# A change to a kernel

A Trainium2 kernel in raw Bass. Each change is traced through the code before it is run; then its result is given, and at the end why.

## The inputs

The reference program's inputs, by name, type and shape:

~~~text
r_dense_features: float32 [2048, 128]
ids: int32 [2048, 26]
tbl_0: float32 [1250, 128]
tbl_1: float32 [12500, 128]
tbl_2: float32 [1250, 128]
tbl_3: float32 [1250, 128]
tbl_4: float32 [125000, 128]
tbl_5: float32 [1250, 128]
tbl_6: float32 [1000, 128]
tbl_7: float32 [1000, 128]
tbl_8: float32 [1250, 128]
tbl_9: float32 [1000, 128]
tbl_10: float32 [12500, 128]
tbl_11: float32 [12500, 128]
tbl_12: float32 [1000, 128]
tbl_13: float32 [1250, 128]
tbl_14: float32 [1000, 128]
tbl_15: float32 [1000, 128]
tbl_16: float32 [1250, 128]
tbl_17: float32 [1000, 128]
tbl_18: float32 [1000, 128]
tbl_19: float32 [1250, 128]
tbl_20: float32 [1000, 128]
tbl_21: float32 [1000, 128]
tbl_22: float32 [12500, 128]
tbl_23: float32 [1250, 128]
tbl_24: float32 [12500, 128]
tbl_25: float32 [12500, 128]
W_top1: float32 [479, 512]
b_top1: float32 [512]
W_top2: float32 [512, 256]
b_top2: float32 [256]
W_top3: float32 [256, 1]
~~~

## The kernel

This version passes the check below. Parts that the changes do not touch are left out, as marked.

~~~python
import concourse.bass as bass
from concourse import mybir
from contextlib import ExitStack
BATCH = 2048
DIM = 128
TABLE_ROWS = [1250, 12500, 1250, 1250, 125000, 1250, 1000, 1000, 1250, 1000, 12500, 12500, 1000,
              1250, 1000, 1000, 1250, 1000, 1000, 1250, 1000, 1000, 12500, 1250, 12500, 12500]
N_TABLES = len(TABLE_ROWS)
FEATURES = N_TABLES + 1
HIDDEN1 = 512
HIDDEN2 = 256
TILE = 128
N_TILES = BATCH // TILE
SLOTS = 2
GROUPS = N_TILES // SLOTS
# ... lines 16 to 22 stand in the diff
N_RESIDENT = min(ONEHOTS)
GATHERED_TABLES = TABLE_ORDER[:N_TABLES - N_RESIDENT]
N_GATHERED = len(GATHERED_TABLES)
SPLIT = 1 + N_TABLES - N_ONEHOT
# ... lines 27 to 32 stand in the diff
PER_BANK = 512 // TILE
BATCHES = [[min(PER_BANK, N_TABLES - x - i) for i in range(0, N_TABLES - x, PER_BANK)] for x in ONEHOTS]
BATCH_SIZES = [size for q in range(GROUPS) for b in range(SLOTS) for size in BATCHES[q]]
EMB_SLOTS = 6
PACK = 4
GMM = TILE // PACK
CHUNK = 8
CHUNKS = GMM // CHUNK
PAIR_G = FEATURES - 1
HALVES = 2
PER_HALF = PACK // HALVES
ROWS = 128 // HALVES
# ... lines 45 to 51 stand in the diff
BLOCK = 3
PAIR_KT = 3
BLOCKS = [(0, 0, 0), (12, 0, 78), (24, 0, 120),
# ... lines 55 to 61 left out
M1 = HIDDEN1 // 128
M2 = HIDDEN2 // 128
# ... lines 64 to 68 left out
    i, j = sorted((place[f], place[g + 1]))
    return i * (2 * FEATURES - i - 1) // 2 + j - i - 1
def first_table(q):
# ... lines 72 to 77 stand in the diff
    slot = n % EMB_SLOTS
    return slot, sum(BATCH_SIZES[k] for k in range(slot, n + 1, EMB_SLOTS))
def bank_uses(bank, n):
    return len(range(bank, n, 2))
def batches_after(q, i):
    n = len(BATCHES[q])
    return [k for k in range(n) if max(0, ONEHOTS[q] - 1 - n + k) == i]
def build(nc, dense_t, ids, ids_t, tables, w1, w2, b2, w3, scratch, out):
# ... lines 86 to 93 left out
    with ctx:
        def sb(name, shape, dt=fp32):
            return ctx.enter_context(nc.sbuf_tensor(name, shape, dt))
        def pb(name, shape):
            return ctx.enter_context(nc.psum_tensor(name, shape, fp32))
        def sem(name):
            return ctx.enter_context(nc.semaphore(name))
# ... lines 101 to 110 left out
        gram = sb("gram", [GRAM_ROWS, SLOTS, PER_HALF, PAIR_G, GMM])
        with ExitStack() as ctx2:
            last_gram = under("last_gram", [PAIR_G, PAIR_G, TILE])
        table_high = sb("table_high", [OH_PARTS, N_ONEHOT, OH_ROWS * DIM], fp32r)
        table_raw, table_low = over("table", [OH_PARTS, N_ONEHOT, OH_ROWS * DIM])
        row_id_int = sb("row_id_int", [128, OH_ROWS], i32)
        row_id = sb("row_id", [128, OH_ROWS])
        ident_r = sb("ident_r", [N_ONEHOT, N_ONEHOT], fp32r)
        x1 = sb("x1", [128, KT1, GCOLS])
        with nc.sbuf_tensor("ids_cast", [N_ONEHOT, GCOLS], fp32r) as ids_cast:
            pass
        x1_high = sb("x1_high", [128, KT1, GCOLS], fp32r)
        x1_low = sb("x1_low", [128, KT1, GCOLS], fp32r)
        h2 = sb("h2", [128, M2, GCOLS])
        h2_part = sb("h2_part", [128, GCOLS])
        h2_sum = sb("h2_sum", [128, GCOLS])
        ones = sb("ones", [128, 1])
        y = sb("y", [128, N_TILES])
        w1_high = sb("w1_high", [128, KT1, HIDDEN1], fp32r)
        w1_raw, w1_low = over("w1", [128, KT1, HIDDEN1])
        w2_high = sb("w2_high", [128, M1, HIDDEN2], fp32r)
        w2_raw, w2_low = over("w2", [128, M1, HIDDEN2])
# ... lines 133 to 150 stand in the diff
        dense_high = sem("dense_high")
        dense_low = sem("dense_low")
        vectors_loaded = sem("vectors_loaded")
# ... lines 154 to 157 left out
        ids_casted = sem("ids_casted")
        ids_spread = sem("ids_spread")
        setup_done = sem("setup_done")
        table_loaded = [sem(f"table_loaded{i}") for i in range(N_ONEHOT)]
# ... lines 162 to 167 left out
        onehot_made = sem("onehot_made")
        onehot_used = sem("onehot_used")
        products_copied = sem("products_copied")
# ... lines 171 to 173 left out
        gram_copied = sem("gram_copied")
        last_gram_copied = [sem(f"last_gram_copied{i}") for i in range(2)]
        gram_stored = [sem(f"gram_stored{b}") for b in range(SLOTS)]
# ... lines 177 to 182 left out
        h2_made = sem("h2_made")
        h2_copied = sem("h2_copied")
        h2_scaled = sem("h2_scaled")
# ... lines 186 to 188 left out
        last_x1_packed = [[sem(f"last_x1_packed{b}_{kt}") for kt in range(PAIR_KT)] for b in range(SLOTS)]
# ... lines 190 to 196 left out
        last_h2_copied = [sem(f"last_h2_copied{m}") for m in range(M2)]
        out_stored = sem("out_stored")
        def features(f, n, b=None):
            pairs = TILE // PER_HALF
# ... lines 201 to 209 stand in the diff
            src = ps_t[n % 2][:, 0:k * TILE]
            return features(1 + i * PER_BANK, k, b), src.rearrange("d (f m i) -> d f m i", f=k, i=PER_HALF)
        def tile_cols(b):
            return slice(b * TILE, (b + 1) * TILE)
        def gram_copy(b, c):
            n = b * CHUNKS + c
            src = ps_g[n % 2][0:GRAM_ROWS, :, 0:GRAM_M].rearrange("p k (g i) -> p i g k", i=PER_HALF)
            return gram[:, b, :, :, c * CHUNK:(c + 1) * CHUNK], src
        def last_gram_copy(c, s):
            at = s * GMM + c * CHUNK
            src = ps_g[c % 2][s * LAST_ROWS:s * LAST_ROWS + PAIR_G, :, 0:PAIR_G]
            return last_gram[:, :, at:at + CHUNK], src.rearrange("f k g -> f g k")
        def stored_block(q, b, j):
            at = b * TILE + j * GMM
            first, i = j // PER_HALF * ROWS, j % PER_HALF
            return scratch[q % 2, :, :, at:at + GMM], gram[first + i:first + GRAM_M:PER_HALF, b, i, :, :]
# ... lines 226 to 228 left out
        def last_block(f, kt, row):
            n, g = block_size(f)
            return x1[row:row + n * g, kt, tile_cols(1)], last_gram[f:f + n, f:PAIR_G, :]
# ... lines 232 to 247 stand in the diff
            return (ps_m[1][0:OH_PARTS, :], table_raw[:, table, part], table_high[:, table, part],
                    table_low[:, table, part])
        def late_weights(n):
            w, first, last = WEIGHT_PARTS[n]
            _, raw, high, low = weights[w]
            k = slice(first, last)
            return (ps_m[1][:, :].rearrange("p (k n) -> p k n", k=last - first), raw[:, k, :], high[:, k, :],
                    low[:, k, :])
        def group_ids(q, first, last):
            src = ids_t[q:q + 1, first * GCOLS:last * GCOLS].to_broadcast([128, (last - first) * GCOLS])
            return ids_by_table[:, first:last, :].rearrange("p i s -> p (i s)"), src
# ... lines 259 to 272 stand in the diff
                    sp.wait_ge(x1_packed, 16 * N_MOVES * (q - 1))
                for j in range(PACK):
                    sp.dma_start(*stored_block(q, b, j)).then_inc(gram_stored[b], 16)
            def pack_x1(q):
                if q > 0:
                    sp.wait_ge(x1_high_made, q)
                    sp.wait_ge(x1_low_made, q)
                for b in range(SLOTS):
                    sp.wait_ge(gram_stored[b], 16 * PACK * (q + 1))
                for move in BLOCKS:
                    sp.dma_start(*packed_block(q, slice(0, GCOLS), *move)).then_inc(x1_packed, 16)
            def load_dense(q):
                sp.wait_ge(dense_copied, q)
                sp.wait_ge(dense_high, q)
# ... lines 287 to 294 stand in the diff
                pack_x1(q)
            store_gram(LAST, 0)
            sp.wait_ge(x1_high_made, LAST)
            sp.wait_ge(x1_low_made, LAST)
            sp.wait_ge(gram_stored[0], 16 * PACK * GROUPS)
            for kt in range(PAIR_KT - 1):
                for move in KT_BLOCKS[kt]:
                    sp.dma_start(*packed_block(LAST, tile_cols(0), *move)).then_inc(last_x1_packed[0][kt], 16)
            sp.wait_ge(last_gram_copied[0], CHUNKS)
            sp.wait_ge(last_gram_copied[1], CHUNKS)
            for kt, move in ((0, KT_BLOCKS[0][1]), (0, KT_BLOCKS[0][2]), (1, KT_BLOCKS[1][1]), (2, KT_BLOCKS[2][2])):
                sp.dma_start(*last_block(*move)).then_inc(last_x1_packed[1][kt], 16)
            sp.wait_ge(y_copied, LAST)
            sp.dma_start(out_v, y[:, :]).then_inc(out_stored, 16)
            sp.wait_ge(out_stored, 16)
        @block.gpsimd
        def _(pool):
            pool.memset(ident[:, :], 0.0).then_inc(ident_ready, 1)
            pool.wait_ge(ident_ready, 1)
            pool.affine_select(out=ident[:, :], in_=ident[:, :], compare_op=ALU.not_equal, fill=1.0,
                               base=0, pattern=[[-1, 128]], channel_multiplier=1).then_inc(ident_ready, 1)
            pool.iota(row_id_int[:, :], pattern=[[1, OH_ROWS]], base=0, channel_multiplier=OH_ROWS)\
# ... lines 317 to 331 left out
            pool.wait_ge(x1_high_made, LAST)
            pool.wait_ge(x1_low_made, LAST)
            pool.wait_ge(gram_stored[0], 16 * PACK * GROUPS)
            for move in KT_BLOCKS[PAIR_KT - 1]:
                pool.dma_start(*packed_block(LAST, tile_cols(0), *move)).then_inc(last_x1_packed[0][PAIR_KT - 1], 16)
            pool.wait_ge(last_gram_copied[0], CHUNKS)
            pool.wait_ge(last_gram_copied[1], CHUNKS)
# ... lines 339 to 341 left out
        def _(pe):
            def spread_ids(i):
                table = table_of(0, i)
                nc.tensor.matmul(ps_m[i % 2][:, 0:GCOLS], ident_r[:, table:table + 1].to_broadcast([N_ONEHOT, 128]),
                                 ids_cast[:, :], start=True, stop=True).then_inc(ids_spread, 1)
# ... lines 347 to 365 stand in the diff
                for k in range(OH_ROWS):
                    dims = slice(k * DIM, (k + 1) * DIM)
                    if q == 0 and i < LATE_TABLES:
                        last = nc.tensor.matmul(onehot_rows(q, i, 1), table_raw[:, table, dims], rows[:, k, :].bitcast(fp32),
                                                start=(k == 0), stop=(k == OH_ROWS - 1))
                        continue
                    for part in (table_high, table_low):
                        last = nc.tensor.matmul(onehot_rows(q, i, 1), part[:, table, dims], rows[:, k, :],
                                                start=(k == 0 and part is table_high),
                                                stop=(k == OH_ROWS - 1 and part is table_low))
                last.then_inc(onehot_used, 1)
                if q == 0 and i + 3 < ONEHOTS[0]:
                    pe.wait_ge(onehot_made, n + 2)
                    spread_ids(i + 3)
            def transpose_batch(q, b, i):
                n = batch_at(q, b, i)
                slot, count = batch_slot(n)
                pe.wait_ge(gathered[slot], 16 * count)
                if n >= 2:
                    pe.wait_ge(bank_copied[n % 2], bank_uses(n % 2, n))
# ... lines 386 to 393 stand in the diff
            def features_ready(q, b):
                for bank in range(2):
                    pe.wait_ge(bank_copied[bank], bank_uses(bank, batch_at(q, b + 1)))
# ... lines 397 to 407 stand in the diff
                        m, rows = (first + k) * HALVES + h, slice(h * ROWS, h * ROWS + GRAM_M)
                        last = nc.tensor.matmul(ps_g[buffer][rows, k, 0:GRAM_M],
                                                featT[:, m, 0:PAIR_G, :].rearrange("d f i -> d (f i)"),
                                                featT[:, m, 1:FEATURES, :], start=True, stop=True)
                return last
            def last_gram_products(c):
                for k in range(CHUNK):
                    for j in range(PACK):
                        m, i = (GMM + c * CHUNK + k) * HALVES + j // PER_HALF, j % PER_HALF
                        rows = slice(j * LAST_ROWS, j * LAST_ROWS + PAIR_G)
                        last = nc.tensor.matmul(ps_g[c % 2][rows, k, 0:PAIR_G], featT[:, m, 0:PAIR_G, i],
# ... lines 419 to 427 stand in the diff
                    pe.wait_ge(last_gram_copied[0], c - 1)
                    pe.wait_ge(last_gram_copied[1], c - 1)
                else:
                    pe.wait_ge(gram_copied, SLOTS * CHUNKS * LAST + CHUNKS + c - 1)
                last_gram_products(c).then_inc(gram_made, 1)
            def split_products(out, w_high, w_low, x_high, x_low, first, final):
                nc.tensor.matmul(out, w_high, x_high, start=first, stop=False)
                nc.tensor.matmul(out, w_high, x_low, start=False, stop=False)
                return nc.tensor.matmul(out, w_low, x_high, start=False, stop=final)
            def x1_ready(u):
                pe.wait_ge(x1_high_made, u + 1)
                pe.wait_ge(x1_low_made, u + 1)
                pe.wait_ge(dense_high, u + 1)
                pe.wait_ge(dense_low, u + 1)
                if u == 0:
                    pe.wait_ge(late_low_made, N_LATE)
            def layer1(u, m):
                if m == 1 and u > 0:
                    pe.wait_ge(y_copied, u)
                if m >= 2:
                    pe.wait_ge(h1_low_made, M1 * u + m - 1)
                for kt in range(KT1):
                    n = KT_ROWS[kt]
                    w = slice(m * 128, (m + 1) * 128)
                    last = split_products(h_bank(m), w1_high[0:n, kt, w], w1_low[0:n, kt, w],
                                          x1_high[0:n, kt, :], x1_low[0:n, kt, :], kt == 0, kt == KT1 - 1)
                last.then_inc(h1_made, 1)
            def layer2(u):
                def products(m, kts):
                    w = slice(m * 128, (m + 1) * 128)
                    for kt in kts:
                        last = split_products(h_bank(m), w2_high[:, kt, w], w2_low[:, kt, w],
                                              h1_high[:, kt, :], h1_low[:, kt, :], kt == 0, kt == M1 - 1)
                    return last
                pe.wait_ge(h1_low_made, M1 * (u + 1) - 1)
                products(0, range(M1 - 1))
                pe.wait_ge(h1_low_made, M1 * (u + 1))
                products(1, range(M1 - 1))
                for m in range(M2):
                    products(m, [M1 - 1]).then_inc(h2_made, 1)
            def layer3(u):
                pe.wait_ge(h2_summed, u + 1)
                for b in range(SLOTS):
                    last = nc.tensor.matmul(ps_y[:, b:b + 1], h2_sum[:, tile_cols(b)], ones[:, :], start=True, stop=True)
                last.then_inc(y_made, 1)
            def last_layer1(kt):
                n = KT_ROWS[kt]
                for m in range(M1):
                    if kt == PAIR_KT and m >= 2:
                        pe.wait_ge(h2_copied, M2 * (LAST - 1) + m - 1)
                    w = slice(m * 128, (m + 1) * 128)
                    last = split_products(last_h1_banks[m], w1_high[0:n, kt, w], w1_low[0:n, kt, w],
                                          x1_high[0:n, kt, :], x1_low[0:n, kt, :], kt == PAIR_KT, kt == PAIR_KT - 1)
                    if kt == PAIR_KT - 1:
                        last.then_inc(last_h1_made, 1)
            def last_layer2():
                for kt in range(M1):
                    pe.wait_ge(last_h1_high, kt + 1)
                    pe.wait_ge(last_h1_low, kt + 1)
                    for m in range(M2):
                        w = slice(m * 128, (m + 1) * 128)
                        last = split_products(last_h2_banks[m], w2_high[:, kt, w], w2_low[:, kt, w],
                                              h1_high[:, kt, :], h1_low[:, kt, :], kt == 0, kt == M1 - 1)
                        if kt == M1 - 1:
                            last.then_inc(last_h2_made, 1)
            def last_layer3(kt):
                for b in range(SLOTS):
                    last = nc.tensor.matmul(last_y_banks[b][:, 1:2], h2[:, kt, tile_cols(b)], w3_sb[:, kt:kt + 1],
# ... lines 496 to 502 stand in the diff
                features_ready(q, 0)
                for c in range(CHUNKS):
                    gram_chunk(q, 0, c)
                transpose_batch(q, 1, 1)
            pe.wait_ge(ids_casted, 1)
            pe.wait_ge(setup_done, 3)
# ... lines 509 to 530 stand in the diff
            first_tile(LAST)
# ... lines 532 to 543 stand in the diff
            pe.wait_ge(last_gram_copied[0], CHUNKS)
            pe.wait_ge(last_gram_copied[1], CHUNKS)
            pe.wait_ge(h2_summed, LAST)
            for b in range(SLOTS):
                last = nc.tensor.matmul(last_y_banks[b][:, 0:1], h2_sum[:, tile_cols(b)], ones[:, :], start=True, stop=True)
            last.then_inc(y_made, 1)
# ... lines 550 to 554 left out
            for kt in range(M2):
                pe.wait_ge(last_h2_copied[kt], 1)
                last = last_layer3(kt)
            last.then_inc(y_made, 1)
# ... lines 559 to 581 stand in the diff
                    make_onehot(q, i)
            def copy_transposes(q, i):
                n = batch_at(q, 1, i)
                dve.wait_ge(transposed, n + 1)
                nc.vector.tensor_copy(*transposed_batch(q, 1, i)).then_inc(bank_copied[n % 2], 1)
            def copy_last_gram(c):
                dve.wait_ge(gram_made, SLOTS * CHUNKS * LAST + CHUNKS + c + 1)
                for s in range(PACK // 2, PACK):
                    last = nc.vector.tensor_copy(*last_gram_copy(c, s))
                last.then_inc(last_gram_copied[1], 1)
            def split_x1(q):
                dve.wait_ge(x1_high_made, q + 1)
                at = slice(0, 128), slice(0, PAIR_KT)
                nc.vector.tensor_sub(x1_low[at], x1[at], x1_high[at].bitcast(fp32)).then_inc(x1_low_made, 1)
            def split_dense(q):
                dve.wait_ge(dense_high, q + 1)
                nc.vector.tensor_sub(x1_low[:, PAIR_KT, :], x1[:, PAIR_KT, :],
                                     x1_high[:, PAIR_KT, :].bitcast(fp32)).then_inc(dense_low, 1)
            def split_h1(u, m):
                dve.wait_ge(h1_high_made, M1 * u + m + 1)
                nc.vector.scalar_tensor_tensor(
                    h1_low[:, m, :], h_bank(m), 0.0, h1_high[:, m, :].bitcast(fp32),
                    op0=ALU.max, op1=ALU.subtract).then_inc(h1_low_made, 1)
# ... lines 605 to 608 left out
            def sum_h2(u):
                dve.wait_ge(h2_scaled, u + 1)
                dve.wait_ge(y_made, u)
                nc.vector.scalar_tensor_tensor(h2_sum[:, :], h2[:, 1, :], w3_sb[:, 1:2], h2_part[:, :],
                                               op0=ALU.mult, op1=ALU.add).then_inc(h2_summed, 1)
            def split_late_table(n):
                dve.wait_ge(late_high_made, n + 1)
                bank, _, high, low = late_table(n)
                nc.vector.tensor_sub(low, bank, high.bitcast(fp32)).then_inc(late_low_made, 1)
            def split_weights(n):
                dve.wait_ge(late_high_made, 2 * LATE_TABLES + n + 1)
                bank, _, high, low = late_weights(n)
                nc.vector.tensor_sub(low, bank, high.bitcast(fp32)).then_inc(late_low_made, 1)
            def split_table(i):
                for h, part in enumerate(table_halves):
                    dve.wait_ge(table_in_bank[h], i + 1)
                    nc.vector.tensor_sub(table_low[:, i, part], table_banks[h],
                                         table_high[:, i, part].bitcast(fp32)).then_inc(table_low_made, 1)
# ... lines 627 to 631 left out
            nc.vector.tensor_copy(ident_r[:, :], ident[0:N_ONEHOT, 0:N_ONEHOT]).then_inc(setup_done, 1)
            dve.wait_ge(first_ids_loaded, 16)
            nc.vector.tensor_copy(ids_cast[:, :], ids_by_table[0:N_ONEHOT, 0, :]).then_inc(ids_casted, 1)
            dve.wait_ge(row_ids_cast, 1)
            make_onehots(0, 0, ONEHOT_BUFS + 1)
            for i in range(N_SPLIT):
                split_table(i)
                if ONEHOT_BUFS + 1 + i < N_ONEHOT:
# ... lines 640 to 663 stand in the diff
                    continue
                for m in range(M1):
                    split_h1(q - 1, m)
# ... lines 667 to 695 stand in the diff
            for m in range(M1):
                dve.wait_ge(last_h1_high, m + 1)
                nc.vector.scalar_tensor_tensor(
                    h1_low[:, m, :], last_h1_banks[m], 0.0, h1_high[:, m, :].bitcast(fp32),
                    op0=ALU.max, op1=ALU.subtract).then_inc(last_h1_low, 1)
            dve.wait_ge(y_made, LAST)
            dve.wait_ge(last_h2_made, 2)
            nc.vector.tensor_scalar(h2[:, 1, :], last_h2_banks[1], b2_sb[:, 1:2], 0.0, op0=ALU.add, op1=ALU.max)\
                .then_inc(last_h2_copied[1], 1)
        @block.scalar
        def _(act):
            act.dma_start(ids_by_table[0:N_ONEHOT, 0, :], ids_t[0:1, :].rearrange("o (i s) -> (o i) s", i=N_ONEHOT))\
                .then_inc(first_ids_loaded, 16)
            act.dma_start(x1[:, PAIR_KT, :], dense_t[:, 0:GCOLS]).then_inc(dense_loaded, 16)
            with nc.allow_non_contiguous_dma(reason="512 values, once"):
                act.dma_start(b2_sb[:, :], b2.rearrange("(m p) -> p m", p=128)).then_inc(vectors_loaded, 16)
                act.dma_start(w3_sb[:, :], w3.rearrange("(m p) o -> p (m o)", p=128)).then_inc(vectors_loaded, 16)
# ... lines 713 to 721 left out
            def copy_products(q, j):
                n = min(2, ONEHOTS[q] - 2 * j)
                act.wait_ge(onehot_used, ONEHOTS_AT[q] + 2 * j + n)
                nc.scalar.activation(
                    features(SPLIT + table_of(q, 2 * j), n),
                    onehot_rows(q, 2 * j, n).rearrange("d (f m i) -> d f m i", f=n, i=PER_HALF),
                    ACT.Copy).then_inc(products_copied, 1)
            def copy_transposes(q, i):
                n = batch_at(q, 0, i)
                act.wait_ge(transposed, n + 1)
                nc.scalar.activation(*transposed_batch(q, 0, i), ACT.Copy).then_inc(bank_copied[n % 2], 1)
            def split_late(n, bank, raw, high, _):
                if n == 0:
                    act.wait_ge(onehot_made, ONEHOTS[0])
# ... lines 736 to 739 left out
            def split_late_table(n):
                act.wait_ge(onehot_used, n // 2 + 1)
                split_late(n, *late_table(n))
            def split_weights(n):
                act.wait_ge(weights_loaded[WEIGHT_PARTS[n][0]], 16)
                split_late(2 * LATE_TABLES + n, *late_weights(n))
            def copy_first_half(q):
                act.wait_ge(dense_loaded, 16 * (q + 1))
                for h in range(HALVES):
                    src = x1[:, PAIR_KT, :].rearrange("d (b h i k) -> d b h i k", b=SLOTS, h=HALVES, i=PER_HALF)
                    last = nc.scalar.activation(
                        featT[:, h::HALVES, 0, :].rearrange("d (b k) i -> d b k i", b=SLOTS),
                        src[:, :, h, :, :].rearrange("d b i k -> d b k i"), ACT.Copy)
                last.then_inc(dense_copied, 1)
# ... lines 754 to 767 stand in the diff
                    act.wait_ge(gram_stored[b], 16 * PACK * q)
                dst, src = gram_copy(b, c)
                nc.scalar.activation(dst, src, ACT.Copy).then_inc(gram_copied, 1)
            def copy_last_gram(c):
                act.wait_ge(gram_made, SLOTS * CHUNKS * LAST + CHUNKS + c + 1)
                for s in range(PACK // 2):
                    last = nc.scalar.activation(*last_gram_copy(c, s), ACT.Copy)
                last.then_inc(last_gram_copied[0], 1)
            def split_x1(q):
                act.wait_ge(x1_packed, 16 * N_MOVES * (q + 1))
                at = slice(0, 128), slice(0, PAIR_KT)
                nc.scalar.activation(x1_high[at], x1[at], ACT.Copy).then_inc(x1_high_made, 1)
            def split_dense():
                nc.scalar.activation(x1_high[:, PAIR_KT, :], x1[:, PAIR_KT, :], ACT.Copy).then_inc(dense_high, 1)
            def split_last_x1(b, cols, kts):
# ... lines 783 to 788 left out
                at = slice(0, 128), slice(kts[0], kts[-1] + 1), cols
                nc.scalar.activation(x1_high[at], x1[at], ACT.Copy).then_inc(last_x1_high, 1)
            def relu1(u, blocks=range(M1)):
                for m in blocks:
                    act.wait_ge(h1_made, M1 * u + m + 1)
                    nc.scalar.activation(h1_high[:, m, :], h_bank(m), ACT.Relu).then_inc(h1_high_made, 1)
            def relu2(u):
                act.wait_ge(h2_summed, u)
                for m in range(M2):
                    act.wait_ge(h2_made, M2 * u + m + 1)
                    nc.scalar.activation(h2[:, m, :], h_bank(m), ACT.Relu, bias=b2_sb[:, m:m + 1])\
                        .then_inc(h2_copied, 1)
                act.wait_ge(h2_copied, M2 * (u + 1))
                nc.scalar.activation(h2_part[:, :], h2[:, 0, :], ACT.Copy, scale=w3_sb[:, 0:1]).then_inc(h2_scaled, 1)
            def copy_scores(u):
                act.wait_ge(y_made, u + 1)
                nc.scalar.activation(y[:, SLOTS * u:SLOTS * (u + 1)], ps_y, ACT.Copy).then_inc(y_copied, 1)
            for q in range(GROUPS):
                copy_first_half(q)
                if q > 1:
                    copy_scores(q - 2)
                for c in range(CHUNKS):
# ... lines 811 to 837 stand in the diff
            act.wait_ge(x1_low_made, LAST)
            act.wait_ge(last_gram_copied[0], CHUNKS)
            act.wait_ge(last_gram_copied[1], CHUNKS)
# ... lines 841 to 845 left out
            act.wait_ge(h2_made, M2 * LAST)
            for m in range(M1):
                act.wait_ge(last_h1_made, m + 1)
                nc.scalar.activation(h1_high[:, m, :], last_h1_banks[m], ACT.Relu).then_inc(last_h1_high, 1)
            act.wait_ge(y_made, LAST)
            act.wait_ge(last_h2_made, 1)
            nc.scalar.activation(h2[:, 0, :], last_h2_banks[0], ACT.Relu, bias=b2_sb[:, 0:1])\
                .then_inc(last_h2_copied[0], 1)
            act.wait_ge(y_made, GROUPS)
            nc.scalar.activation(y[:, SLOTS * (LAST - 1):].rearrange("p (u b) -> p u b", u=2), last_y, ACT.Copy)\
                .then_inc(y_copied, 1)
def w1_rows(a, b1, np):
    rows = np.zeros((KT1, 128, HIDDEN1), a.dtype)
# ... lines 859 to 863 left out
    rows[0, BIAS_ROW] = b1
    rows[PAIR_KT] = a[FEATURES * (FEATURES - 1) // 2:]
# ... lines 866 to 896 left out
~~~

## The check

Each version is built for the chip and then run in the instruction-level simulator with its race detector on. The run must end, and the outputs must be finite and agree with the reference within bounds. A version can fail by a data race, a semaphore race, a deadlock, NaN or inf, wrong values, a read of memory that it has not written, or a refusal by the build. The simulator fills memory that was never written with NaN and refuses most reads of bytes that still belong to an earlier tile. The race detector takes semaphore waits and drains, with what follows from them, as order. Queue order serves between TensorE's matmuls and transposes, except in the row-tile case below; on another engine it does not order a compute instruction's write after an earlier compute instruction's read, whatever the distance. It also counts as data races, when nothing orders them, two engines on one PSUM bank and 32-partition quadrant, reads included; two matmuls from different row tiles of one tiling mode into one bank and quadrant; and two Pool instructions in which different Q7 cores both read or both write the same 16 partitions, the cores being counted from each operand's start partition. A wait on an engine's compute instruction covers its earlier compute instructions. Most reads of SBUF or PSUM bytes last written under another tensor's name are refused, padding included.

## Change 1, to the kernel above

~~~diff
--- before.py
+++ after.py
@@ -16,7 +16,7 @@
 GCOLS = SLOTS * TILE
 LAST = GROUPS - 1
 N_ONEHOT = 10
-ONEHOTS = [10, 10, 10, 10, 9, 9, 9, 9]
+ONEHOTS = [N_ONEHOT] * GROUPS
 SMALL = min(TABLE_ROWS)
 ONEHOT_TABLES = [f for f in range(N_TABLES) if TABLE_ROWS[f] == SMALL][:N_ONEHOT]
 TABLE_ORDER = [f for f in range(N_TABLES) if f not in ONEHOT_TABLES] + ONEHOT_TABLES
@@ -27,6 +27,8 @@
 OH_ROWS = 8
 OH_PARTS = SMALL // OH_ROWS
 ONEHOT_BUFS = 3
+AHEAD = 2
+SHARED = ONEHOT_BUFS - 1
 LATE_TABLES = 2
 N_SPLIT = N_ONEHOT - LATE_TABLES
 LOAD_PARTS = 112
@@ -45,7 +47,7 @@
 GRAM_M = PER_HALF * PAIR_G
 LAST_ROWS = 128 // PACK
 GRAM_ROWS = (HALVES - 1) * ROWS + GRAM_M
-PER_GRAM = CHUNK * 128 // GCOLS
+PER_PAIR = 2
 ONEHOTS_AT = [sum(ONEHOTS[:q]) for q in range(GROUPS + 1)]
 COPIES_AT = [sum(-(-x // 2) for x in ONEHOTS[:q]) for q in range(GROUPS + 1)]
 BATCHES_AT = [SLOTS * sum(len(sizes) for sizes in BATCHES[:q]) for q in range(GROUPS + 1)]
@@ -72,6 +74,16 @@
     return N_ONEHOT - ONEHOTS[q]
 def table_of(q, i):
     return (N_SPLIT + i) % N_ONEHOT if q == 0 else first_table(q) + i
+def onehot_place(q, i):
+    return i % ONEHOT_BUFS if i % ONEHOT_BUFS == SHARED else (i % ONEHOT_BUFS + q) % SHARED
+def place_free(q, i):
+    if i >= ONEHOT_BUFS:
+        return ONEHOTS_AT[q] + i - ONEHOT_BUFS + 1
+    if q == 0:
+        return 0
+    return ONEHOTS_AT[q - 1] + 1 + max(k for k in range(ONEHOTS[q - 1]) if onehot_place(q - 1, k) == onehot_place(q, i))
+def early_onehots(q):
+    return 1 if q == 2 else 2
 def batch_at(q, b, i=0):
     return BATCHES_AT[q] + b * len(BATCHES[q]) + i
 def batch_slot(n):
@@ -133,18 +145,22 @@
         w3_sb = sb("w3_sb", [128, M2])
         b2_sb = sb("b2_sb", [128, M2])
         ident = sb("ident", [128, 128])
+        onehot_own = sb("onehot_own", [128, SHARED, OH_ROWS, GCOLS], fp32r)
         with ExitStack() as ctx3:
             h1_high = ctx3.enter_context(nc.sbuf_tensor("h1_high", [128, M1, GCOLS], fp32r))
             h1_low = ctx3.enter_context(nc.sbuf_tensor("h1_low", [128, M1, GCOLS], fp32r))
-        onehot = sb("onehot", [128, ONEHOT_BUFS, OH_ROWS, GCOLS], fp32r)
+        onehot_shared = sb("onehot_shared", [128, OH_ROWS, GCOLS], fp32r)
+        onehots = [onehot_own[:, k, :, :] for k in range(SHARED)] + [onehot_shared[:, :, :]]
         ps_t = [pb(f"ps_t{i}", [128, PER_BANK * TILE]) for i in range(2)]
-        ps_g = [pb(f"ps_g{i}", [128, CHUNK, 128]) for i in range(2)]
+        ps_p = [pb(f"ps_p{i}", [128, PER_PAIR * GCOLS]) for i in range(2)]
+        gram_banks = pb("gram_banks", [128, 2, CHUNK, 512 // CHUNK])
+        ps_g = [gram_banks[:, i, :, :] for i in range(2)]
         ps_m = [pb(f"ps_m{i}", [128, 512]) for i in range(2)]
         ps_y = ps_m[1][:, 0:SLOTS]
         ps_rows = ps_m[0][:, 512 - OH_ROWS:]
         ids_loaded = sem("ids_loaded")
         first_ids_loaded = sem("first_ids_loaded")
-        group_ids_loaded = sem("group_ids_loaded")
+        group_ids_loaded = [sem(f"group_ids_loaded{i}") for i in range(2)]
         gathered = [sem(f"gathered{i}") for i in range(EMB_SLOTS)]
         dense_loaded = sem("dense_loaded")
         dense_copied = sem("dense_copied")
@@ -201,9 +217,8 @@
             m = slice(0, SLOTS * pairs) if b is None else slice(b * pairs, (b + 1) * pairs)
             return featT[:, m, f:f + n, :].rearrange("d m f i -> d f m i")
         def onehot_rows(q, i, n):
-            at = i % PER_GRAM * GCOLS
-            buffer = ps_g[0 if q == 0 else i // PER_GRAM % 2]
-            return buffer[:, :, :].rearrange("p k n -> p (k n)")[:, at:at + n * GCOLS]
+            at = i % PER_PAIR * GCOLS
+            return ps_p[(COPIES_AT[q] + i // PER_PAIR) % 2][:, at:at + n * GCOLS]
         def transposed_batch(q, b, i):
             n = batch_at(q, b, i)
             k = BATCH_SIZES[n]
@@ -232,16 +247,15 @@
         def h_bank(m):
             return ps_m[m % 2][:, 0:GCOLS]
         last_h1_banks = [ps[:, 0:GCOLS] for ps in ps_t + ps_m]
-        last_h2_banks = [ps_g[1][:, m * CHUNK // 2:m * CHUNK // 2 + SLOTS, :].rearrange("p k n -> p (k n)")
-                         for m in range(M2)]
-        last_y_banks = [ps_g[0][:, b * CHUNK // 2, 0:2] for b in range(SLOTS)]
-        last_y = ps_g[0][:, 0:CHUNK:CHUNK // 2, 0:2].rearrange("p b u -> p u b")
-        table_banks = [ps_g[1][0:OH_PARTS, h * CHUNK // 2:(h + 1) * CHUNK // 2, :].rearrange("p k n -> p (k n)")
-                       for h in range(2)]
+        last_h2_banks = [ps_p[m][:, 0:GCOLS] for m in range(M2)]
+        last_y_banks = [ps_g[b][:, 0, 0:2] for b in range(SLOTS)]
+        last_y = gram_banks[:, :, 0, 0:2].rearrange("p b u -> p u b")
+        table_banks = [ps_g[h][0:OH_PARTS, :, :].rearrange("p k n -> p (k n)") for h in range(2)]
         table_halves = [slice(h * PER_BANK * TILE, (h + 1) * PER_BANK * TILE) for h in range(2)]
         weights = [(w1.rearrange("(k p) n -> p k n", p=128), w1_raw, w1_high, w1_low),
                    (w2.rearrange("(k p) n -> p k n", p=128), w2_raw, w2_high, w2_low)]
         WEIGHT_PARTS = [(0, k, k + 1) for k in range(KT1)] + [(1, k, k + 2) for k in range(0, M1, 2)]
+        WEIGHTS_AFTER, WEIGHTS_AHEAD = [3, 5, 7, 9], [3, 5, 8, 9]
         N_LATE = 2 * LATE_TABLES + len(WEIGHT_PARTS)
         def late_table(n):
             table, part = N_SPLIT + n // 2, table_halves[n % 2]
@@ -259,14 +273,21 @@
         block = ctx.enter_context(nc.Block())
         @block.sync
         def _(sp):
+            def load_ids(q, part):
+                first, last = ((0, ONEHOT_BUFS), (ONEHOT_BUFS, ONEHOTS[q]))[part]
+                at = first_table(q)
+                sp.dma_start(*group_ids(q, at + first, at + last)).then_inc(group_ids_loaded[part], 16)
             sp.dma_start(ids_all[:, :, :].rearrange("p t f -> p (t f)"), ids_v).then_inc(ids_loaded, 16)
             for i in range(N_ONEHOT):
                 table = table_of(0, i)
                 src = tables[ONEHOT_TABLES[table]].rearrange("(p k) d -> p (k d)", k=OH_ROWS)
                 for p in (slice(0, LOAD_PARTS), slice(LOAD_PARTS, OH_PARTS)):
                     sp.dma_start(table_raw[p, table, :], src[p, :]).then_inc(table_loaded[table], 16)
+            sp.wait_ge(ids_casted, 1)
+            load_ids(1, 0)
             for n, (src, raw, _, _) in enumerate(weights):
                 sp.dma_start(raw[:, :, :], src).then_inc(weights_loaded[n], 16)
+            load_ids(1, 1)
             def store_gram(q, b):
                 sp.wait_ge(gram_copied, CHUNKS * (SLOTS * q + b + 1))
                 if q > 1:
@@ -287,8 +308,11 @@
                 sp.wait_ge(dense_low, q)
                 sp.dma_start(x1[:, PAIR_KT, :], dense_t[:, q * GCOLS:(q + 1) * GCOLS]).then_inc(dense_loaded, 16)
             for q in range(LAST):
-                sp.wait_ge(onehot_made, ONEHOTS_AT[q + 1])
-                sp.dma_start(*group_ids(q + 1, first_table(q + 1), N_ONEHOT)).then_inc(group_ids_loaded, 16)
+                if q > 0:
+                    sp.wait_ge(onehot_made, ONEHOTS_AT[q] + ONEHOT_BUFS)
+                    load_ids(q + 1, 0)
+                    sp.wait_ge(onehot_made, ONEHOTS_AT[q + 1])
+                    load_ids(q + 1, 1)
                 store_gram(q, 0)
                 load_dense(q + 1)
                 store_gram(q, 1)
@@ -347,19 +371,16 @@
             def onehot_product(q, i):
                 table = table_of(q, i)
                 n = ONEHOTS_AT[q] + i
-                rows = onehot[0:OH_PARTS, n % ONEHOT_BUFS, :, :]
+                rows = onehots[onehot_place(q, i)][0:OH_PARTS, :, :]
+                pair = COPIES_AT[q] + i // PER_PAIR
                 if q == 0:
                     if i < LATE_TABLES:
                         pe.wait_ge(table_loaded[table], 32)
                     else:
                         pe.wait_ge(table_high_made, table + 1)
                         pe.wait_ge(table_low_made, 2 * (table + 1))
-                    if i >= PER_GRAM:
-                        pe.wait_ge(products_copied, (i - PER_GRAM) // 2 + 1)
-                elif i in (0, PER_GRAM):
-                    pe.wait_ge(gram_copied, CHUNKS * SLOTS * q - (1 if i == 0 else 0))
-                elif i == 2 * PER_GRAM:
-                    pe.wait_ge(products_copied, COPIES_AT[q] + 1)
+                if i % PER_PAIR == 0 and pair >= 2:
+                    pe.wait_ge(products_copied, pair - 1)
                 if q == 1 and table >= N_SPLIT:
                     pe.wait_ge(late_low_made, 2 * (table - N_SPLIT + 1))
                 pe.wait_ge(onehot_made, n + 1)
@@ -386,8 +407,8 @@
                 for k in range(BATCH_SIZES[n]):
                     last = nc.tensor.transpose(ps_t[n % 2][:, k * TILE:(k + 1) * TILE], emb[:, slot, k, :], ident[:, :])
                 last.then_inc(transposed, 1)
-            def products_and_transposes(q):
-                for i in range(ONEHOTS[q]):
+            def products_and_transposes(q, first=0):
+                for i in range(first, ONEHOTS[q]):
                     onehot_product(q, i)
                     for k in batches_after(q, i):
                         transpose_batch(q, 0, k)
@@ -397,11 +418,9 @@
                 if b == 0:
                     pe.wait_ge(dense_copied, q + 1)
                     pe.wait_ge(products_copied, COPIES_AT[q + 1])
-            def keep_busy(n, buffer=1):
-                if buffer == 1:
-                    pe.wait_ge(gram_copied, CHUNKS)
+            def keep_busy(n):
                 for _ in range(n):
-                    nc.tensor.matmul(ps_g[buffer][:, CHUNK - 1, :], ident[:, :], ident[:, :], start=True, stop=True)
+                    nc.tensor.matmul(ps_p[1][:, 0:128], ident[:, :], ident[:, :], start=True, stop=True)
             def gram_products(buffer, first):
                 for k in range(CHUNK):
                     for h in range(HALVES):
@@ -419,9 +438,9 @@
                                                 featT[:, m, 1:FEATURES, i], start=True, stop=True)
                 return last
             def gram_chunk(q, b, c):
-                n = b * CHUNKS + c
+                n = (SLOTS * q + b) * CHUNKS + c
                 if n >= 2:
-                    pe.wait_ge(gram_copied, SLOTS * CHUNKS * q + n - 1)
+                    pe.wait_ge(gram_copied, n - 1)
                 gram_products(n % 2, b * GMM + c * CHUNK).then_inc(gram_made, 1)
             def last_gram_chunk(c):
                 if c >= 2:
@@ -496,7 +515,7 @@
                                             start=(kt == 0), stop=(kt == M2 - 1))
                 return last
             def first_tile(q):
-                products_and_transposes(q)
+                products_and_transposes(q, AHEAD if q == 1 else 0)
                 if q > 1:
                     layer3(q - 2)
                 transpose_batch(q, 1, 0)
@@ -509,22 +528,26 @@
             for i in range(2):
                 spread_ids(i)
             pe.wait_ge(ident_ready, 2)
-            keep_busy(6, 0)
+            keep_busy(6)
             pe.wait_ge(onehot_made, 1)
             spread_ids(2)
-            for q in range(LAST):
+            first_tile(0)
+            transpose_batch(0, 1, 2)
+            onehot_product(1, 0)
+            transpose_batch(0, 1, 3)
+            for i in range(1, AHEAD):
+                onehot_product(1, i)
+            features_ready(0, 1)
+            for c in range(CHUNKS):
+                gram_chunk(0, 1, c)
+            for q in range(1, LAST):
                 first_tile(q)
-                if q > 0:
-                    x1_ready(q - 1)
+                x1_ready(q - 1)
                 for m in range(M1):
-                    if q > 0:
-                        layer1(q - 1, m)
+                    layer1(q - 1, m)
                     if 2 + m < len(BATCHES[q]):
                         transpose_batch(q, 1, 2 + m)
-                if q == 0:
-                    keep_busy(4)
-                if q > 0:
-                    layer2(q - 1)
+                layer2(q - 1)
                 features_ready(q, 1)
                 for c in range(CHUNKS):
                     gram_chunk(q, 1, c)
@@ -532,12 +555,12 @@
             x1_ready(LAST - 1)
             for m in range(M1):
                 layer1(LAST - 1, m)
-                if 2 + m < len(BATCHES[LAST]):
-                    transpose_batch(LAST, 1, 2 + m)
+            transpose_batch(LAST, 1, 2)
+            layer2(LAST - 1)
+            transpose_batch(LAST, 1, 3)
             features_ready(LAST, 1)
             for c in range(CHUNKS):
                 last_gram_chunk(c)
-            layer2(LAST - 1)
             pe.wait_ge(dense_high, GROUPS)
             pe.wait_ge(dense_low, GROUPS)
             last_layer1(PAIR_KT)
@@ -559,23 +582,21 @@
         @block.vector
         def _(dve):
             def make_onehot(q, i):
-                n = ONEHOTS_AT[q] + i
                 if q == 0:
                     dve.wait_ge(ids_spread, i + 1)
                     ids_at, rows_at = ps_m[i % 2][:, 0:GCOLS], row_id[:, :]
                 else:
-                    dve.wait_ge(group_ids_loaded, 16 * q)
+                    dve.wait_ge(group_ids_loaded[0 if i < ONEHOT_BUFS else 1], 16 * q)
                     dve.wait_ge(rows_placed, 1)
                     ids_at, rows_at = ids_by_table[:, table_of(q, i), :], ps_rows
-                if n >= ONEHOT_BUFS:
-                    dve.wait_ge(onehot_used, n - ONEHOT_BUFS + 1)
-                if i < ONEHOT_BUFS and q > 1:
+                if place_free(q, i) > 0:
+                    dve.wait_ge(onehot_used, place_free(q, i))
+                if early_onehots(q) <= i < ONEHOT_BUFS and q > 1:
                     dve.wait_ge(h2_copied, M2 * (q - 2) + 1)
-                if n % ONEHOT_BUFS == 0 and i < ONEHOT_BUFS and q > 1:
                     dve.wait_ge(h2_made, M2 * (q - 1))
                 shape = [128, OH_ROWS, GCOLS]
                 nc.vector.tensor_tensor(
-                    onehot[:, n % ONEHOT_BUFS, :, :], ids_at.unsqueeze(1).to_broadcast(shape),
+                    onehots[onehot_place(q, i)], ids_at.unsqueeze(1).to_broadcast(shape),
                     rows_at.unsqueeze(2).to_broadcast(shape), ALU.is_equal).then_inc(onehot_made, 1)
             def make_onehots(q, first, last):
                 for i in range(first, last):
@@ -640,24 +661,30 @@
                     make_onehot(0, ONEHOT_BUFS + 1 + i)
             nc.vector.tensor_copy(ps_rows, row_id_int[:, :]).then_inc(rows_placed, 1)
             make_onehot(1, 0)
-            copy_transposes(0, 0)
             split_late_table(0)
             make_onehot(1, 1)
+            copy_transposes(0, 0)
             split_late_table(1)
-            for i in range(1, len(BATCHES[0])):
-                copy_transposes(0, i)
+            copy_transposes(0, 1)
+            copy_transposes(0, 2)
             split_late_table(2)
+            split_late_table(3)
+            copy_transposes(0, 3)
             make_onehot(1, 2)
-            split_late_table(3)
             split_dense(0)
+            split_weights(0)
             for q in range(1, GROUPS):
                 for i in range(ONEHOT_BUFS, ONEHOTS[q]):
                     make_onehot(q, i)
-                    if q == 1 and i - ONEHOT_BUFS < len(WEIGHT_PARTS) - 1:
-                        split_weights(i - ONEHOT_BUFS)
-                copy_transposes(q, 0)
+                    if q == 1 and i in WEIGHTS_AFTER:
+                        split_weights(1 + WEIGHTS_AFTER.index(i))
+                if q < LAST:
+                    make_onehot(q + 1, 0)
                 if q == 1:
                     split_weights(len(WEIGHT_PARTS) - 1)
+                elif q < LAST:
+                    make_onehot(q + 1, 1)
+                copy_transposes(q, 0)
                 split_x1(q - 1)
                 copy_transposes(q, 1)
                 if q == LAST:
@@ -667,29 +694,18 @@
                     if 2 + m < len(BATCHES[q]):
                         copy_transposes(q, 2 + m)
                 split_dense(q)
-                make_onehot(q + 1, 0)
+                make_onehots(q + 1, early_onehots(q + 1), ONEHOT_BUFS)
                 sum_h2(q - 1)
-                make_onehots(q + 1, 1, ONEHOT_BUFS)
-            for m in range(2):
+            for m in range(M1):
                 split_h1(LAST - 1, m)
-                copy_transposes(LAST, 2 + m)
-            for i in range(4, len(BATCHES[LAST])):
-                copy_transposes(LAST, i)
-            for m in range(2, M1):
-                split_h1(LAST - 1, m)
+            copy_transposes(LAST, 2)
             split_dense(LAST)
+            sum_h2(LAST - 1)
+            copy_transposes(LAST, 3)
             dve.wait_ge(onehot_used, ONEHOTS_AT[GROUPS])
             for c in range(CHUNKS):
                 copy_last_gram(c)
             dve.wait_ge(vectors_loaded, 32)
-            for m in range(M2):
-                dve.wait_ge(h2_made, M2 * (LAST - 1) + m + 1)
-                nc.vector.tensor_scalar(h2[:, m, :], h_bank(m), b2_sb[:, m:m + 1], 0.0, op0=ALU.add, op1=ALU.max)\
-                    .then_inc(h2_copied, 1)
-            dve.wait_ge(h2_copied, M2 * LAST)
-            nc.vector.tensor_scalar(h2_part[:, :], h2[:, 0, :], w3_sb[:, 0:1], None, op0=ALU.mult)\
-                .then_inc(h2_scaled, 1)
-            sum_h2(LAST - 1)
             split_last_x1(0, tile_cols(0), slice(0, PAIR_KT))
             for kt in range(PAIR_KT):
                 split_last_x1(1 + kt, tile_cols(1), slice(kt, kt + 1))
@@ -754,14 +770,16 @@
                 for i in range(ONEHOTS[q]):
                     if q == 0 and i < N_SPLIT:
                         split_table(i)
-                    if q == 1 and i < len(WEIGHT_PARTS) - 1:
-                        split_weights(i)
                     if i % 2 == 1 or i == ONEHOTS[q] - 1:
                         copy_products(q, i // 2)
                     for k in batches_after(q, i):
                         copy_transposes(q, k)
+                    if q == 0 and i == N_SPLIT - 1:
+                        split_late_table(0)
+                    if q == 1 and i in WEIGHTS_AHEAD:
+                        split_weights(2 + WEIGHTS_AHEAD.index(i))
                 if q == 0:
-                    split_late_table(0)
+                    split_late_table(1)
             def copy_gram(q, b, c):
                 act.wait_ge(gram_made, CHUNKS * (SLOTS * q + b) + c + 1)
                 if c == 0 and q > 0:
@@ -811,27 +829,23 @@
                     if q > 0 and c == 2:
                         split_x1(q - 1)
                     copy_gram(q, 0, c)
-                    if q == 0 and c == 0:
-                        split_late_table(1)
-                    if q == 1 and c == 0:
-                        split_weights(len(WEIGHT_PARTS) - 1)
+                if q == 0:
+                    split_late_table(2)
+                    split_dense()
+                    split_late_table(3)
+                    split_weights(0)
+                else:
+                    relu1(q - 1)
+                    split_dense()
+                    if q == 1:
+                        act.wait_ge(vectors_loaded, 32)
+                    relu2(q - 1)
                 if q == LAST:
                     continue
-                if q == 0:
-                    split_late_table(2)
-                else:
-                    relu1(q - 1)
-                split_dense()
-                if q == 1:
-                    act.wait_ge(vectors_loaded, 32)
-                if q > 0:
-                    relu2(q - 1)
                 for c in range(CHUNKS):
                     copy_gram(q, 1, c)
-                    if q == 0 and c == 1:
-                        split_late_table(3)
-            relu1(LAST - 1)
-            split_dense()
+                if q == 0:
+                    split_weights(1)
             act.wait_ge(onehot_used, ONEHOTS_AT[GROUPS])
             for c in range(CHUNKS):
                 copy_last_gram(c)
~~~

### Trace

1. Hunks in order.
 - ONEHOTS becomes ten per group.
 - AHEAD, SHARED, PER_PAIR, onehot_place, place_free and early_onehots are added.
 - SBUF: `onehot` becomes onehot_own (two places) and onehot_shared (one place, on the bytes of h1).
 - PSUM: ps_p gets two banks, and gram_banks holds both ps_g. group_ids_loaded becomes two semaphores.
 - onehot_rows, last_h2_banks, last_y_banks and table_banks move.
 - SP: ids load in two parts. PE: new product waits, keep_busy on ps_p[1], gram waits by global n, two products of group 1 early, and a new tail order.
 - DVE: new onehot waits, order and tail. ACT: late tables and weights move, and relu2 of LAST-1 moves to ACT.

2. PSUM space. ps_t takes 2 banks and ps_p takes 2 (2 × 256 × 4 = 2048 B each). gram_banks is 2 × 8 × 64 × 4 = 4096 B, 2 banks, and ps_m takes 2, which gives 8. GRAM_M = 2 × 26 = 52 fits in 64. A pair writes 2 × 256 columns, one bank exactly, and each matmul stays inside one bank.

3. SBUF. onehot_own is 16384 B and onehot_shared 8192 B, the old 24576 B. h1_high plus h1_low is 4096 + 4096 = 8192 B, exactly under onehot_shared. N_RESIDENT rises to 10, so 16 tables are gathered in batches of 4,4,4,4.

4. Does gram_copy read unwritten partitions? It reads rows 0:116, while the products write 0:52 and 64:116. Rows 52..63 were once written by one-hot products in ps_g, which have now moved. `table_banks = [ps_g[h][0:OH_PARTS, :, :]...]` covers 125 partitions and all 512 words of both banks under the name gram_banks. DVE's split_table reads both after `table_in_bank[h]`. So rows 52..63 hold finite table data before chunk 0. PE reaches chunk 0 after `table_low_made` 16, so the table readers are done. Closed.

5. Product banks. Pair = 5q + i//2, and the wait is products_copied >= pair-1. Pair 2 waits 1; pair 5 (q=1, i=0) waits 4, so pair 3 has left ps_p[1]; pair 39 waits 38. Each frees pair-2. keep_busy writes ps_p[1] only before pair 1, on PE, with no reader.

6. One-hot places. q=0 uses 0,1,2,0,...; q=1 uses 1,0,2,.... place_free(1,0): place 1, last k=7, count 8. (1,1): place 0, k=9, count 10. (1,2): k=8, count 9. (2,0): place 0, k=7 of group 1, count 18. (1,9): 17. Each covers the last PE reader. DVE makes them in index order: for q=1, (2,0) then (2,1),(2,2); for q>=2, (q+1,0),(q+1,1), then (q+1,2). `onehot_made` matches PE's n+1.

7. Does the shared place meet h1? make_onehot(Q,2) waits h2_made >= 2(Q-1), so layer2(Q-2) has read h1. In the other direction, relu1(Q-1) waits for h1_made of a layer1 issued after group Q's products, which covers their reads. Places 0 and 1 have no alias.

8. ps_rows lies in ps_m[0], so an early one-hot could share a bank with PE or ACT. make_onehot(q+1,0) and (q+1,1) precede split_x1(q-1). PE's layer1(q-1,0) waits `x1_low_made` q, made after them. The previous users, layer2(q-2) and relu2 m=0, were awaited by make_onehot(q,2) through h2_made and h2_copied. For q=1 the spreads are done, and the late parts use ps_m[1]. Closed.

9. Ids. load_ids(1,0) waits ids_casted, after DVE has read the first ids. load_ids(2,0) waits onehot_made 13, so tables 0..2 are read. load_ids(2,1) waits 20. Each semaphore's earlier 16 was awaited by DVE before the next load, so two transfers never share a count. The Trainium skill (DMA: Bandwidth & Descriptors) warns that two in-flight DMAs on one semaphore can satisfy a wait too early; here they are separated.

10. Early products (1,0),(1,1) precede gram (0,1) on PE. Can ACT overwrite featT? copy_products(1,0) waits onehot_used 12, which alone would not cover gram (0,1). ACT has first run copy_gram(0,1,3) with gram_made 8, which covers those reads. batches_after(1,·) gives i=5..8, so starting at 2 skips no transpose.

11. Deadlock in group 0. ACT's late table 0 needs onehot_made 10, which needs used 7; ACT has passed copy_products(0,3), so PE has used 8. DVE make(1,0) needs used 8 and (1,1) needs used 10. DVE copies n=4 and n=5; PE sends n=6 after bank_copied[0] 3 and n=7 after bank_copied[1] 3. Late tables 2 and 3 on ACT follow copy_gram(0,0,·). DVE split 3 precedes copy n=7, and ACT reaches table 3 without n=7. No cycle.

12. Deadlock in group 1. ACT's weight part 1 follows gram (0,1), and DVE takes it at i=3. ACT's part 2 follows used 14, which needs onehot 3, made before DVE's part 2 at i=5. Part 3 follows used 16 and DVE takes it at 7. Part 4 on ACT is at i=8, after used 18 and transpose k=3, with onehot 8 made; DVE takes it at 9. Part 5 on ACT needs used 20, and onehot 9 precedes DVE's part 4. make(2,0) needs SP past pack_x1(0), whose gram stores are already served. x1_ready(0) waits N_LATE = 10, freeing ps_m[1].

13. Middle group 3. make(4,1) waits used 40, PE's product (3,9). PE reaches it before x1_ready(2), so DVE's delayed split_x1(2) does not hold it. ACT needs dense_loaded, whose SP waits use split_dense(2), already issued. load_ids(4,0) follows pack_x1(2), which needs split_x1(1). Closed.

14. Gram chunks. Global n waits gram_copied n-1: n=8 waits 7, freeing chunk 6. last_gram_chunk(0) waits 59, freeing chunk 58 in bank 0.

15. Tail. PE: layer1(6,·), transpose n=62 (bank_copied[0] 31, n=60 copied), layer2(6), transpose n=63. DVE: split_h1, copy 62, split_dense(7) after dense_high 8, sum_h2(6) after h2_scaled 7, copy 63. ACT gives dense_high after relu1(6), then relu2(6) after h2_summed 6. The order is acyclic. h2_copied reaches 14 for ps_m reuse. ps_p is free since products_copied 40. last_y in both ps_g banks follows both last_gram_copied counts; column 0 completes before column 1 starts. y_copied ends at 7, which SP awaits.

16. Removed waits. The DVE relu block's vectors_loaded reaches sum_h2 through ACT's wait at q=1 and h2_scaled. The pool gather lines and aliases of ids_by_table are not printed; no printed line shows a conflict.

17. No fault was found. The riskiest new access is the early one-hot's read of ps_m[0], closed by x1_low_made gating layer1; next is gram_copy's rows 52..63, closed by the full-bank table writes. The forecast is a pass.

Verdict before the run: it passes the check (chance of passing: 84 in 100).

### Result

The version passed the check. It also gave the right result on a Trainium2 chip.

## Why change 1 passed

A near version failed with a data race:

~~~text
PsumBankConflict: PSUM bank conflict (core 0): DVE READ(ps_m0) and the earlier Activation READ(ps_m0) both use PSUM bank 6, partitions 0-31, and nothing orders them: the earlier instruction is Activation instruction #90 and engine DVE is only synchronized with Activation instructions through #89.
Prior Instruction I-5624 : ACT Activation wait:S[h2_made]>=1 out=[dt.float32@h2_set:[[512, 128], [1, 256]]] in=[dt.float32@ps_m0_set:[[512, 128], [1, 256]], dt.float32@b2_sb_set:[[2, 128], [1, 1]], 1, 0] func=ActivationFunctionType.Relu  update:S[h2_copied]++1
[cut]
~~~

From that version to this one:

~~~diff
--- before.py
+++ after.py
@@ -593,4 +593,5 @@
                     dve.wait_ge(onehot_used, place_free(q, i))
                 if early_onehots(q) <= i < ONEHOT_BUFS and q > 1:
+                    dve.wait_ge(h2_copied, M2 * (q - 2) + 1)
                     dve.wait_ge(h2_made, M2 * (q - 1))
                 shape = [128, OH_ROWS, GCOLS]
~~~

The easiest break is the DVE read of `ps_rows`, which is `ps_m[0][:, 512 - OH_ROWS:]`, while ACT's `relu2` reads `h_bank(0)` in the same bank. For group 2, `early_onehots` returns 1. So `make_onehots(q + 1, early_onehots(q + 1), ONEHOT_BUFS)` at q=1 builds (2,1) and (2,2) late, around `relu2(0)`.

For that one-hot the code waits `h2_made` >= 2 and `h2_copied` >= M2 * 0 + 1 = 1. The first shows only that PE has finished both blocks of layer2(0). ACT's m=0 read itself waits for `h2_made` >= 1, so it may still be running. Only `dve.wait_ge(h2_copied, M2 * (q - 2) + 1)` orders DVE behind it.

The near version lacks that line. Its message names ACT I-5624, which waits `S[h2_made]>=1`, reads `ps_m0` and increments `h2_copied`: `relu2(0)`, m=0. DVE was synchronized only through ACT #89, and this is #90. The DVE reader is cut; likely it is (2,1).

The rule, two engines on one bank and quadrant with reads included, comes from the check and the message. The Trainium skill's PSUM page measured such read pairs on trn2 raising `PSUM_COLLISION`. The near version on a chip is not run.

From group 3 on, early one-hots lie between the previous group's waited (q,2) and `split_x1(q - 1)`, which gates `layer1`. The early (2,0) follows a (1,2) without these waits, but it precedes `split_x1(0)`, so no layer has yet used the bank.

The trace in hindsight. The forecast was right. Step 8 decided it, and its general argument holds from q=2 on: `make_onehot(q,2)` waits through `h2_made` and `h2_copied`, and `x1_low_made` gates layer1.

Step 8 is false at q=1: "make_onehot(q+1,0) and (q+1,1) precede split_x1(q-1)". There only (2,0) precedes `split_x1(0)`, since `elif q < LAST` is skipped. (2,1) comes after `split_dense(1)` and is held by its own `h2_copied` >= 1. That is likely the near version's pair, so step 8 closed the risk for the early one-hots but not for this one. Step 17 repeats the gap by crediting `x1_low_made`.

The pass settles step 16's doubt about unprinted gather lines and aliases for this version only.

To carry over. When one-hots that read a corner of a shared PSUM bank move to other points in a queue, check each one, first group included, for a wait on the other engine's completed read, not only on the matmul that both follow.
